# A change to a kernel

A Trainium2 kernel in raw Bass. Each change is traced through the code before it is run; then its result is given, and at the end why.

## The inputs

The reference program's inputs, by name, type and shape:

~~~text
x: float32 [8, 1024, 128]
adj: float32 [8, 1024, 1024]
L0_gnn_W_t: float32 [128, 128]
L0_gnn_b_t: float32 [128]
L0_gnn_W_h: float32 [128, 128]
L0_gnn_theta: float32 [128, 128]
L0_ffn_Wr: float32 [128, 8]
L0_ffn_W1s: float32 [128, 512]
L0_ffn_b1s: float32 [512]
L0_ffn_W2s: float32 [512, 128]
L0_ffn_b2s: float32 [128]
L0_ffn_W1p: float32 [8, 128, 512]
L0_ffn_b1p: float32 [8, 512]
L0_ffn_W2p: float32 [8, 512, 128]
L0_ffn_b2p: float32 [8, 128]
L1_gnn_W_lin: float32 [128, 128]
L1_gnn_b_lin: float32 [128]
L1_gnn_W_q: float32 [128, 128]
L1_gnn_W_k: float32 [128, 128]
L1_gnn_ln_g: float32 [128]
L1_gnn_ln_b: float32 [128]
L1_ffn_W_fx: float32 [512, 128]
L1_ffn_b_fx: float32 [512]
L1_ffn_W_x: float32 [512, 128]
L1_ffn_b_x: float32 [512]
L1_ffn_W_slice: float32 [64, 64]
L1_ffn_b_slice: float32 [64]
L1_ffn_temperature: float32 [1, 8, 1, 1]
L1_ffn_hy_in_w: float32 [1168, 512]
L1_ffn_hy_conv_w: float32 [640, 3]
L1_ffn_hy_conv_b: float32 [640]
L1_ffn_hy_dt_bias: float32 [8]
L1_ffn_hy_A_log: float32 [8]
L1_ffn_hy_D: float32 [8]
L1_ffn_hy_fcD_w: float32 [8, 512]
L1_ffn_hy_norm_w: float32 [512]
L1_ffn_hy_out_w: float32 [512, 512]
L1_ffn_out_w: float32 [128, 512]
L1_ffn_out_b: float32 [128]
~~~

## The kernel

This version passes the check below. Parts that the changes do not touch are left out, as marked.

~~~python
import concourse.bass as bass
from concourse import mybir
from contextlib import ExitStack
fp32 = mybir.dt.float32
fp32r = mybir.dt.float32r
ALU = mybir.AluOpType
ACT = mybir.ActivationFunctionType
AX = mybir.AxisListType
P = 128
B, N, D = 8, 1024, 128
T = N // P
HALF = 512
# ... lines 13 to 17 left out
G = 256
RT, ST = G // P, GS // P
# ... lines 20 to 22 left out
LEADING = 10
ROUTED = 2 * TOK // G + E_N - 1
# ... lines 25 to 29 left out
ROWS = E_N * CAP + E_N * G
NW, NR = 5, 9
i32, u32 = mybir.dt.int32, mybir.dt.uint32
class Chain:
    def __init__(self, eng, sem):
        self.eng, self.sem, self.base, self.n = eng, sem, 0, 0
    def at(self, base):
        self.base, self.n = base, 0
    def step(self, ins):
        ins.then_inc(self.sem, 1)
        self.n += 1
    def wait(self):
        self.eng.wait_ge(self.sem, self.base + self.n)
    def link(self, ins):
        self.step(ins)
        self.wait()
# ... lines 46 to 53 left out
def exists(i):
    return not isinstance(i, int) or i < B
def wait(eng, sem, value):
    if not isinstance(value, int) or value > 0:
        eng.wait_ge(sem, value)
def tiled(x):
    return x.rearrange("(t p) d -> p t d", p=P)
def transposes(pe, out, src, ident):
    last = []
    for t in range(T):
        mm = pe.transpose(out[:, t, :], src[:, t, :], ident[:, :])
        if t % 4 == 3:
            last.append(mm)
    return last
# ... lines 68 to 72 left out
        self.mean = [sb(f"mean{u}", [P, T]) for u in range(2)]
        self.ve = [sb(f"ve{u}", [P, T]) for u in range(2)]
        self.rstd = [sb(f"rstd{u}", [P, T]) for u in range(2)]
        self.var_ready, self.rstd_ready = sem("var_ready"), sem("rstd_ready")
        self.step = sem("norm_step")
    def stats(self, dve, x, i, u):
        chain = Chain(dve, self.step)
        chain.at(3 * i)
        st, sums = self.st, self.sums
        for t in range(T):
            ins = dve.bn_stats(st[:, t, :], x[:, t, :])
        chain.link(ins)
        dve.tensor_tensor(sums[:, :, :], st[:, :, 1:3], st[:, :, 4:6], ALU.add)
        chain.link(dve.tensor_tensor(self.dm[:, :], st[:, :, 1], st[:, :, 4], ALU.subtract))
        dve.tensor_scalar(self.mean[u][:, :], sums[:, :, 0], 0.5, None, ALU.mult)
        dve.scalar_tensor_tensor(out=self.dm2[:, :], in0=self.dm[:, :], scalar=0.25, in1=self.dm[:, :],
                                 op0=ALU.mult, op1=ALU.mult)
        chain.link(dve.tensor_scalar(self.var[:, :], sums[:, :, 1], 1.0 / D, LN_EPS, ALU.mult, ALU.add))
        dve.tensor_tensor(self.ve[u][:, :], self.var[:, :], self.dm2[:, :], ALU.add).then_inc(self.var_ready, 1)
    def power(self, pool, power, i, u):
        pool.wait_ge(self.var_ready, i + 1)
        pool.tensor_tensor(self.rstd[u][:, :], self.ve[u][:, :], power[:, 0:T], ALU.pow).then_inc(self.rstd_ready, 1)
    def apply(self, dve, x, xn, i, u):
        dve.wait_ge(self.rstd_ready, i + 1)
        for t in range(T):
            ins = dve.tensor_scalar(xn[:, t, :], x[:, t, :], self.mean[u][:, t:t + 1], self.rstd[u][:, t:t + 1],
                                    ALU.subtract, ALU.mult)
        return ins
# ... lines 101 to 112 left out
def front_stage(nc, x_in, x_mid, xT_all, sums, rows, ys, kept, adjT, W_t, b_t, W_h, theta, Wr, blobs, ident, results, x0, W3, next_w, gathered,
                done_sems):
    with ExitStack() as ctx:
        sb = lambda name, shape, dt=fp32: ctx.enter_context(nc.sbuf_tensor("a_" + name, shape, dt))
        ps = lambda name, shape: ctx.enter_context(nc.psum_tensor("a_" + name, shape, fp32))
        def sem(name):
            done_sems.append(ctx.enter_context(nc.semaphore("a_" + name)))
            return done_sems[-1]
        W = sb("W", [P, 3, D])
        bias = sb("bias", [P, D])
# ... lines 123 to 125 left out
        power = sb("power", [P, T])
# ... lines 127 to 130 left out
        first_i, first = sb("first_i", [P, E_N], i32), sb("first", [P, E_N])
        X = [sb(f"X{u}", [P, T, D]) for u in range(2)]
        R = [sb(f"R{u}", [P, T, D]) for u in range(2)]
        A = [sb(f"A{u}", [P, T * N]) for u in range(3)]
        xn, xnT = sb("xn", [P, T, D]), sb("xnT", [P, N])
# ... lines 136 to 138 left out
        shift = [sb(f"shift{k}", [P, T]) for k in range(2)]
# ... lines 140 to 143 left out
        O, E = sb("O", [P, T, D]), sb("E", [P, T, D])
        S = [[sb(f"S{u}{k}", [P, T, ROW]) for k in range(2)] for u in range(3)]
# ... lines 146 to 149 left out
        top = [sb(f"top{k}", [P, T]) for k in range(2)]
        best, gap, th = sb("best", [P, T]), sb("gap", [P, T]), sb("th", [P, T])
        both, upto, pos = sb("both", [P, E_N, T]), sb("upto", [P, E_N, T]), sb("pos", [P, E_N, T])
# ... lines 153 to 171 left out
        Y = [carve(0, (3 + u) * GS, [ST, D]) for u in range(3)]
# ... lines 173 to 179 left out
        TP = ps("TP", [P, T, P])
        DG = ps("DG", [P, N])
        FG = ps("FG", [P, 2, HALF])
        AG = ps("AG", [P, N])
        LG = FG[:, 0, 3 * D:3 * D + T * E_N].rearrange("p (t e) -> p t e", t=T)
# ... lines 185 to 189 left out
        w_loaded, consts = sem("w_loaded"), sem("consts")
        x_loaded = [sem(f"x_loaded{u}") for u in range(2)]
# ... lines 192 to 196 left out
        xn_ready, xnT_psum, xnT_ready = sem("xn_ready"), sem("xnT_psum"), sem("xnT_ready")
# ... lines 198 to 208 left out
        dve_step = sem("dve_step")
# ... lines 210 to 250 left out
            def load_x(i):
                wait(sp, xn_ready, i - 1)
                sp.dma_start(X[i % 2][:, :, :], tiled(x_in[i])).then_inc(x_loaded[i % 2], 16)
# ... lines 254 to 473 left out
            def logits(r):
                pe.wait_ge(x2T_ready, NH * r + NH)
                pe.wait_ge(H_ready, T * min(r + 3, B))
                for t in range(T):
                    mm = pe.matmul(LG[:, t, :], x2T[r % 2][:, t * P:(t + 1) * P], Wg[:, :], start=True, stop=True)
                mm.then_inc(logits_psum, 1)
# ... lines 480 to 593 left out
            def copy_xnT(i):
                for h in range(NH):
                    act.wait_ge(xnT_psum, NH * i + h + 1)
                    act.activation(xnT[:, half(h)], TP[:, 4 * h:4 * h + 4, :].rearrange("p t n -> p (t n)"),
                                   ACT.Copy).then_inc(xnT_ready, 1)
# ... lines 599 to 684 left out
        def _(dve):
# ... lines 686 to 693 left out
            def make_shift(n, k, i, done):
                dve.wait_ge(n.rstd_ready, i + 1)
                if i > 0:
                    if k == 0:
                        dve.wait_ge(xn_ready, i)
                    else:
                        dve.wait_ge(s_ready, 2 * i)
                dve.scalar_tensor_tensor(out=shift[k][:, :], in0=n.mean[i % 2][:, :], scalar=-1.0, in1=n.rstd[i % 2][:, :],
                                         op0=ALU.mult, op1=ALU.mult).then_inc(done, 1)
# ... lines 703 to 802 left out
            def read_y(g):
# ... lines 804 to 808 left out
                if is_routed(g):
# ... lines 810 to 812 left out
                    for t in range(RT):
                        ins = dve.tensor_scalar(Y[u][:, t, :], Y[u][:, t, :], rows_of(g)[:, t, D:D + 1], None, ALU.mult)
# ... lines 815 to 869 left out
HEADS, HD = 4, D // 4
# ... lines 871 to 874 left out
SIDE = {0: ("k1", 0), 1: ("q1", 0), 2: ("deg1", -1), 3: ("y0", -2), 5: ("y1", -2), 6: ("x0", 0), 7: ("x1", 0),
# ... lines 876 to 878 left out
def side_counts():
    order = [(what, 0) for what in ("xn0", "xn1", "q0", "k0")]
    for i in range(B + 2):
        for n in range(STEPS):
            what, shift = SIDE.get(n, (None, 0))
# ... lines 884 to 886 left out
def attention_gnn_stage(nc, x_in, ys, slots, kept, X, W, x_out, adjT, b_lin, ln_g, ln_b, ident, gathered,
                        done_sems):
    with ExitStack() as ctx:
        sb = lambda name, shape, dt=fp32: ctx.enter_context(nc.sbuf_tensor("c_" + name, shape, dt))
        ps = lambda name, shape: ctx.enter_context(nc.psum_tensor("c_" + name, shape, fp32))
        sem = lambda name: ctx.enter_context(nc.semaphore("c_" + name))
        bias, gain, shift = sb("bias", [P, D]), sb("gain", [P, D]), sb("shift", [P, D])
        ones = sb("ones", [P, HD])
        power = sb("power", [P, T * HEADS])
        AH = [sb(f"AH{r}", [P, HEADS, HALF]) for r in range(UNITS)]
        A = [sb(f"A{b}", [P, HALF]) for b in range(ADJ_BUFS)]
        Q, K = sb("Q", [P, N]), sb("K", [P, N])
        Y, R = sb("Y", [P, T, D]), sb("R", [P, T, D])
        Gt = [sb(f"G{k}", [P, T, D]) for k in range(2)]
        xnT, YT = sb("xnT", [P, N]), sb("YT", [P, N])
# ... lines 902 to 905 left out
        S = ps("S", [P, HEADS, HALF])
# ... lines 907 to 909 left out
        w_loaded, consts = sem("w_loaded"), sem("consts")
        x_loaded, r_loaded, stored = sem("x_loaded"), sem("r_loaded"), sem("stored")
        adj_loaded = [sem(f"adj_loaded{b}") for b in range(ADJ_BUFS)]
        norm_in = LayerNorm(lambda n, s: sb("i" + n, s), lambda n: sem("i" + n))
        norm_y = LayerNorm(lambda n, s: sb("y" + n, s), lambda n: sem("y" + n))
        pair_ready, x_ready, x_kept = sem("pair_ready"), sem("x_ready"), sem("x_kept")
        xn_ready = sem("xn_ready")
# ... lines 917 to 920 left out
        qk_ready, xs_ready = sem("qk_ready"), sem("xs_ready")
        y_psum, yT_ready, yg_ready = sem("y_psum"), sem("yT_ready"), sem("yg_ready")
        shifted, out_ready = sem("shifted"), sem("out_ready")
        dve_step = sem("dve_step")
        block = ctx.enter_context(nc.Block())
        full = side_counts()
        by_head = lambda a: a.rearrange("p t (h c) -> p t h c", h=HEADS)
        quarter = lambda a: a.rearrange("p (t n) -> p t n", n=P)
        flat = lambda a: a.rearrange("p t d -> p (t d)")
        row = lambda b: b.rearrange("(a n) -> a n", a=1).to_broadcast([P, D])
        cols = lambda half: slice(half * HALF, (half + 1) * HALF)
        tiles = lambda half: slice(half * 4, half * 4 + 4)
# ... lines 933 to 935 left out
        def _(sp):
# ... lines 937 to 944 left out
            def load_x(i):
                sp.wait_ge(side_full, full["xn1", i - 1])
                sp.dma_start(X[:, :, :], tiled(x_in[i])).then_inc(x_loaded, 16)
# ... lines 948 to 1100 left out
        def _(act):
            def copy_xnT(i, half):
                act.wait_ge(side_full, full[f"xn{half}", i])
                act.activation(xnT[:, cols(half)], M[:, :], ACT.Copy).then_inc(side_free, 1)
            def copy_qk(dst, i, name):
                act.wait_ge(side_full, full[name, i])
                act.activation(dst[:, cols(int(name[-1]))], M[:, :], ACT.Copy).then_inc(side_free, 1)
            def copy_Y(i, half):
                wait(act, side_full, full[f"y{half}", i - 1] if i > 0 else 0)
                act.wait_ge(y_psum, STEPS * i + T * half + T)
                act.activation(YT[:, cols(half)], YA[:, half, :], ACT.Copy).then_inc(yT_ready, 1)
            def copy_degrees(i, half):
# ... lines 1113 to 1117 left out
                act.activation(DS[:, :], DG[:, :], ACT.Copy).then_inc(ds_ready, 1)
            act.wait_ge(consts, 2)
# ... lines 1120 to 1124 left out
            for i in range(B + 2):
                for n in range(STEPS):
                    g = STEPS * i + n
                    if is_graph(i):
                        act.wait_ge(s_psum, g + 1)
                        wait(act, y_psum, g - UNITS + 1)
                        act.activation(AH[g % UNITS][:, :, :], S[:, :, :], ACT.Sigmoid, scale=HD ** -0.5).then_inc(att_ready, 1)
# ... lines 1132 to 1151 left out
        def _(dve):
            chain = Chain(dve, dve_step)
            dve.wait_ge(consts, 2)
# ... lines 1155 to 1160 left out
            def stats_x(i):
                dve.wait_ge(x_ready, i)
                norm_in.stats(dve, X, i - 1, (i - 1) % 2)
            def apply_x(i):
                dve.wait_ge(x_kept, 16 * i)
                norm_in.apply(dve, X, X, i - 1, (i - 1) % 2).then_inc(xn_ready, 1)
            def read_degrees(i, half):
                dve.wait_ge(side_full, full[f"deg{half}", i])
                found = M[:, :].rearrange("p (c h k) -> p c h k", c=4, h=HEADS)[:, :, :, 0]
                wait(dve, raw_ready, 2 * i + half - 1)
                dve.tensor_scalar(deg[:, tiles(half), :], found, 1.1754944e-38, None, ALU.max).then_inc(deg_ready, 1)
                dve.tensor_scalar(mask[:, tiles(half), :], found, 0.0, None, ALU.is_gt).then_inc(side_free, 1)
            def scale_X(i, half):
# ... lines 1174 to 1176 left out
                chain.link(dve.tensor_tensor(d[:, tiles(half), :], raw[:, tiles(half), :], mask[:, tiles(half), :], ALU.mult))
                if i > 0:
                    dve.wait_ge(y_psum, STEPS * (i - 1) + T + 4 * half + 4)
                dve.tensor_tensor(by_head(XT[:, tiles(half), :]), by_head(XR[:, tiles(half), :]),
                                  d[:, tiles(half), :].unsqueeze(3).to_broadcast([P, 4, HEADS, HD]),
                                  ALU.mult).then_inc(xs_ready, 1)
            def scale_Y(i, half):
                dve.wait_ge(side_full, full[f"y{half}", i])
                if half == 0:
                    wait(dve, stored, 16 * i)
                dve.tensor_tensor(by_head(Y[:, tiles(half), :]), by_head(quarter(M[:, :])),
                                  dis[i % 2][:, tiles(half), :].unsqueeze(3).to_broadcast([P, 4, HEADS, HD]),
                                  ALU.mult).then_inc(side_free, 1)
            def stats_y(i):
                dve.wait_ge(side_free, full["y1", i])
                norm_y.stats(dve, Y, i, i % 2)
            def gain_Y(i):
                for t in range(T):
                    ins = dve.scalar_tensor_tensor(out=Y[:, t, :], in0=Y[:, t, :], scalar=norm_y.mean[i % 2][:, t:t + 1],
                                                   in1=gain[:, :], op0=ALU.subtract, op1=ALU.mult)
                ins.then_inc(yg_ready, 1)
            def finish(i):
# ... lines 1199 to 1201 left out
                for t in range(T):
                    ins = dve.scalar_tensor_tensor(out=Y[:, t, :], in0=Y[:, t, :], scalar=norm_y.rstd[i % 2][:, t:t + 1],
                                                   in1=R[:, t, :], op0=ALU.mult, op1=ALU.add)
                ins.then_inc(out_ready, 1)
            def leak(a):
                return dve.scalar_tensor_tensor(out=a, in0=a, scalar=0.01, in1=a, op0=ALU.mult, op1=ALU.max)
            def leak_qk(dst, i, name):
                dve.wait_ge(side_free, full[name, i])
                leak(dst[:, cols(int(name[-1]))]).then_inc(qk_ready, 1)
            def make_X(i, half):
                if i == 0:
                    dve.wait_ge(w_loaded, 48)
                dve.wait_ge(side_full, full[f"x{half}", i])
                wait(dve, xs_ready, 2 * i)
                dve.tensor_tensor(XR[:, tiles(half), :], quarter(M[:, :]), bias[:, :].unsqueeze(1).to_broadcast([P, 4, D]),
                                  ALU.add).then_inc(side_free, 1)
                dve.wait_ge(side_free, full[f"x{half}", i])
                chain.step(leak(flat(XR[:, tiles(half), :])))
# ... lines 1220 to 1243 left out
                    if n == (6 if i == 0 else 4) and is_graph(i + 1):
                        apply_x(i + 1)
                    if n == 5 and is_graph(i - 2):
                        stats_y(i - 2)
                    if n == 8 and is_graph(i - 2):
                        gain_Y(i - 2)
                    if n == 9 and is_graph(i - 2):
                        finish(i - 2)
                    if n == 12 and is_graph(i + 1):
                        leak_qk(Q, i + 1, "q0")
                    if n == 14 and is_graph(i + 1):
                        leak_qk(K, i + 1, "k0")
                    if n == 15 and is_graph(i):
                        scale_X(i, 0)
SH, SP_, G_N = 8, 64, 64
INNER = SH * SP_
KT = INNER // P
NS = 64
CONV_K = 3
IN_PROJ = 2 * INNER + 2 * NS + 2 * SH
LAG = 4
SW_BUFS = 6
def slicing_stage(nc, x_in, W_x, b_xT, W_sliceT, b_slice, temperature, W_fxT, b_fx, ident, SWT, ST, scratch):
    with ExitStack() as ctx:
# ... lines 1268 to 1545 stand in the diff
def hydra_stage(nc, in_wT, conv_w, conv_b, dt_bias, A_log, Dp, fcD_wT, norm_w, hy_out_wT, out_wT, dA_rows, ident, ST, M):
    with ExitStack() as ctx:
        sb = lambda name, shape, dt=fp32: ctx.enter_context(nc.sbuf_tensor("h_" + name, shape, dt))
        sem = lambda name: ctx.enter_context(nc.semaphore("h_" + name))
        inw = sb("inw", [P, KT * IN_PROJ])
        in_w = inw[:, :].rearrange("p (k j) -> p k j", k=KT)
        outw = sb("outw", [P, KT, INNER])
        foldw = sb("foldw", [P, KT, D])
        cw, cb = sb("cw", [P, KT, CONV_K]), sb("cb", [P, KT])
        cwn, cbn = sb("cwn", [NS, 2, CONV_K]), sb("cbn", [NS, 2])
        fcD, Dc, nw = sb("fcD", [P, KT, SH]), sb("Dc", [P, KT]), sb("nw", [P, KT])
        dtb, A = sb("dtb", [DTS, 1]), sb("A", [DTS, 1])
        power, ones = sb("power", [P, B]), sb("ones", [P, P])
        diag = sb("diag", [P, G_N])
        XC = sb("XC", [P, KT, ROWS_ALL])
        Z = sb("Z", [P, KT, ROWS_ALL])
        BC = sb("BC", [NS, 2, ROWS_ALL])
        TH = [sb(f"TH{u}", [P, ROWS_ALL]) for u in range(2)]
        dts = TH[1][0:DTS, :]
        m2, rstd = sb("m2", [P, B]), sb("rstd", [P, B])
        tmp = [M[0:DTS, k * ROWS_ALL:(k + 1) * ROWS_ALL] for k in range(6)]
        dA = tmp[5]
        decay = M[:, :].rearrange("p (j b l) -> p j b l", j=DTS, b=BP)
        mix = M[:, 0:SH * BP * G_N].rearrange("p (h b l) -> p h b l", h=SH, b=BP)
        reach = inw[:, 0:DTS * BP * G_N].rearrange("p (j b l) -> p j b l", j=DTS, b=BP)
        OT = inw[:, 0:KT * ROWS_ALL].rearrange("p (k r) -> p k r", k=KT)
        xtok = ST[:, :, :, :].rearrange("p k b g -> p (k b g)").rearrange("p (b c) -> p b c", b=BP)
        YN = ST[:, :, :, :].rearrange("p k b g -> p k (b g)")
# ... lines 1574 to 1578 left out
        dve_step = sem("dve_step")
# ... lines 1580 to 1586 left out
        LOADS = 15
        POOL_CONST, POOL_ENDS, POOL_RSTD = 2, 4, 5
        @block.sync
        def _(sp):
            def load(dst, src):
                sp.dma_start(dst, src).then_inc(loaded, 16)
# ... lines 1593 to 1595 left out
            load(cw[:, :, :], conv_w[0:INNER, :].rearrange("(k p) t -> p k t", p=P))
            load(cwn[:, :, :], conv_w[INNER:INNER + 2 * NS, :].rearrange("(k p) t -> p k t", p=NS))
            load(cb[:, :], conv_b[:, 0:KT])
            load(cbn[:, :], conv_b[0:NS, KT:KT + 2])
            for h in range(2):
                load(dtb[h * SH:(h + 1) * SH, :], col(dt_bias))
                load(A[h * SH:(h + 1) * SH, :], col(A_log))
# ... lines 1603 to 1605 left out
            for dst, src in ((outw, hy_out_wT), (foldw, out_wT)):
                sp.dma_start(dst[:, :, :], src.rearrange("(k p) j -> p k j", p=P)).then_inc(later, 16)
# ... lines 1608 to 1612 left out
            for q in range(2):
                sp.dma_start(decay[q * G_N:(q + 1) * G_N, :, :, :],
                             by_pair[q:q + 1, :, :, :].to_broadcast([G_N, DTS, BP, G_N])).then_inc(decay_loaded, 16)
        @block.gpsimd
        def _(pool):
            pool.memset(power[:, :], -0.5).then_inc(pool_done, 1)
            pool.memset(ones[:, :], 1.0).then_inc(pool_done, 1)
            pool.wait_ge(decay_loaded, 32)
            pool.memset(decay[:, 0:SH, :, 0:1], 0.0).then_inc(pool_done, 1)
            pool.memset(decay[:, SH:DTS, :, G_N - 1:G_N], 0.0).then_inc(pool_done, 1)
            pool.wait_ge(dve_done, DVE_VAR)
            pool.tensor_tensor(rstd[:, :], m2[:, :], power[:, :], ALU.pow).then_inc(pool_done, 1)
        @block.tensor
        def _(pe):
            pe.wait_ge(loaded, 16 * LOADS)
# ... lines 1628 to 1632 left out
            for k in range(KT):
                project(K_[k][:, :], INNER + k * P, P)
            project(K_[4][0:NS, :], 2 * INNER, NS)
            project(K_[5][0:NS, :], 2 * INNER + NS, NS)
            project(K_[6][0:DTS, :], 2 * INNER + 2 * NS, DTS)
            for k, bank in enumerate((7, 0, 1, 2)):
# ... lines 1639 to 1642 left out
            for b in range(BP):
                if b >= 2:
                    pe.wait_ge(act_done, ACT_XTOK + b - 2)
                for k in range(KT):
                    mm = pe.transpose(K_[5 + b % 2][:, k * P:(k + 1) * P], XC[:, k, b * P:(b + 1) * P], ident[:, :])
                mm.then_inc(pe_done, 1)
            pe.wait_ge(dve_done, DVE_C)
            for b in range(B):
                cols = slice(b * G_N, (b + 1) * G_N)
                q = b % 2 * G_N
                mm = pe.matmul(K_[4][q:q + G_N, b // 2 * G_N:(b // 2 + 1) * G_N], BC[:, 0, cols], BC[:, 1, cols],
# ... lines 1654 to 1669 left out
            for k in range(KT):
                for q in range(2):
                    h = 2 * k + q
                    for b in range(B):
                        part = slice(b % 2 * G_N, (b % 2 + 1) * G_N)
                        at = (k % 2 * BP + b // 2) * G_N
# ... lines 1676 to 1690 left out
            for b in range(B):
                bank = (4 + b) % 8
                for k in range(KT):
                    for q in range(2):
                        part = slice(q * SP_, (q + 1) * SP_)
# ... lines 1696 to 1699 left out
        def _(act):
            act.wait_ge(loaded, 16 * LOADS)
            def tanh_half(out, src):
                act.activation(out, src, ACT.Tanh, scale=0.5).then_inc(act_done, 1)
            act.activation(A[:, :], A[:, :], ACT.Exp).then_inc(act_done, 1)
# ... lines 1705 to 1714 left out
            act.activation(tmp[1], tmp[1], ACT.Exp, scale=-1.0).then_inc(act_done, 1)
# ... lines 1716 to 1734 left out
            for b in range(B):
                act.wait_ge(pe_done, PE_M + b)
                act.activation(M[:, b * KT * D:(b + 1) * KT * D], K_[(4 + b) % 8][:, :], ACT.Copy,
                               scale=rstd[:, b:b + 1]).then_inc(act_done, 1)
            act.wait_ge(act_done, ACT_M + B - 1)
        @block.vector
        def _(dve):
            chain = Chain(dve, dve_step)
# ... lines 1743 to 1747 left out
            for w in (cw[:, :, :], cb[:, :], cwn[:, :, :], cbn[:, :]):
                ins = dve.tensor_scalar(w, w, 0.5, None, ALU.mult)
# ... lines 1750 to 1792 left out
            for lo, step in ((0, 1), (half, -1)):
                r, d = inw[:, lo:lo + half], M[:, lo:lo + half]
                ins = dve.tensor_tensor_scan(r[:, ::step], d[:, ::step], r[:, ::step], 0.0, ALU.mult, ALU.add)
            link(ins)
            dve.wait_ge(pe_done, PE_G)
            for j in range(DTS):
                ins = dve.tensor_tensor(reach[:, j, :, :], reach[:, j, :, :],
# ... lines 1800 to 1807 left out
            for k, bank in enumerate((7, 0, 1, 2)):
                link(dve.scalar_tensor_tensor(out=XC[:, k, :], in0=K_[bank][:, :], scalar=Dc[:, k:k + 1], in1=XC[:, k, :],
                                              op0=ALU.add, op1=ALU.mult))
                for odd in range(2):
                    part = XC[:, k, :].rearrange("p (b q l) -> p b q l", b=BP, q=2)[:, :, odd, :]
                    y = K_[3 + k // 2 * 2 + odd][:, k % 2 * BP * G_N:(k % 2 + 1) * BP * G_N]
                    ins = dve.tensor_tensor(part, y.rearrange("p (b l) -> p b l", b=BP), part, ALU.add)
# ... lines 1815 to 1822 left out
def deslicing_stage(nc, x_in, x_out, out_b, SWT, M):
    with ExitStack() as ctx:
        sb = lambda name, shape, dt=fp32: ctx.enter_context(nc.sbuf_tensor("o_" + name, shape, dt))
        sem = lambda name: ctx.enter_context(nc.semaphore("o_" + name))
        bias = sb("bias", [P, D])
        R = [sb(f"R{u}", [P, T, D]) for u in range(2)]
# ... lines 1829 to 1834 left out
        def _(sp):
# ... lines 1836 to 1838 left out
            def body(i, u, first, last):
                sp.wait_ge(summed, 2 * i + 2)
                sp.dma_start(tiled(x_out[i]), R[u][:, :, :]).then_inc(stored, 16)
                if exists(i + 2):
                    sp.wait_ge(stored, 16 * i + 16)
                    load(i + 2, u)
# ... lines 1845 to 1860 left out
        def _(dve):
            def body(i, u, first, last):
                dve.wait_ge(r_loaded[u], 8 * (i - u) + (32, 16)[u])
                dve.tensor_tensor(R[u][:, :, :], R[u][:, :, :], bias[:, :].unsqueeze(1).to_broadcast([P, T, D]),
                                  ALU.add).then_inc(summed, 1)
                dve.wait_ge(out_psum, i + 1)
                dve.wait_ge(summed, 2 * i + 1)
                dve.tensor_tensor(R[u][:, :, :], R[u][:, :, :], OUT[u][:, :, :], ALU.add).then_inc(summed, 1)
            over_batches(dve, body)
def graph_transformer(nc, x, adjT, g0_W_t, g0_b_t, g0_W_h, g0_theta, Wr, expert_blobs,
# ... lines 1871 to 1882 left out
    with ExitStack() as ctx:
        ident = ctx.enter_context(nc.sbuf_tensor("ident", [P, P], fp32))
# ... lines 1885 to 1896 left out
        ST = ctx.enter_context(nc.sbuf_tensor("ST", [P, KT, B, G_N], fp32))
# ... lines 1898 to 1926 left out
def kernel(**inputs):
# ... lines 1928 to 1933 left out
    for i, a in enumerate(laid_out({name: _np.asarray(v) for name, v in inputs.items()})):
        a = _np.ascontiguousarray(a)
        arrays[f"in_{i}_dram"] = a
        args.append(nc.dram_tensor(f"in_{i}_dram", a.shape, _mybir.dt.from_np(a.dtype), kind="ExternalInput").ap())
# ... lines 1938 to 1941 left out
~~~

## The check

Each version is built for the chip and then run in the instruction-level simulator with its race detector on. The run must end, and the outputs must be finite and agree with the reference within bounds. A version can fail by a data race, a semaphore race, a deadlock, NaN or inf, wrong values, a read of memory that it has not written, or a refusal by the build. The simulator fills memory that was never written with NaN and refuses most reads of bytes that still belong to an earlier tile.

## Change 1, to the kernel above

~~~diff
--- before.py
+++ after.py
@@ -1268,278 +1268,273 @@
         sb = lambda name, shape, dt=fp32: ctx.enter_context(nc.sbuf_tensor("s_" + name, shape, dt))
         ps = lambda name, shape: ctx.enter_context(nc.psum_tensor("s_" + name, shape, fp32))
         sem = lambda name: ctx.enter_context(nc.semaphore("s_" + name))
-        wx = scratch[0:SP_, 0:SH * P].rearrange("c (h d) -> c h d", h=SH)
-        bx = scratch[0:SP_, SH * P:2 * SH * P].rearrange("c (h d) -> c h d", h=SH)
-        bxc, wsl = sb("bxc", [SP_, SH]), sb("wsl", [SP_, G_N])
-        bsl, temp = sb("bsl", [P, G_N]), sb("temp", [P, SH])
-        Wc, bias = sb("Wc", [P, INNER]), sb("bias", [P, INNER])
-        wfx, bfx = sb("wfx", [P, INNER]), sb("bfx", [1, INNER])
+        LAST = D - 1
+        wx = scratch[0:SP_ + 1, 0:SH * P].rearrange("c (h d) -> c h d", h=SH)
+        wlast = scratch[:, SH * P:SH * P + INNER]
+        bxc, wsl = sb("bxc", [SP_, SH]), sb("wsl", [SP_ + 1, G_N])
+        temp = sb("temp", [P, SH])
+        Wc, wfx = sb("Wc", [P, INNER]), sb("wfx", [P, INNER])
         power = sb("power", [P, T])
         X = ST[:, 0:KT // 2, :, :].rearrange("p k b g -> p (k b g)").rearrange("p (t d) -> p t d", t=T)
-        xn = [sb(f"xn{u}", [P, T, D + 1]) for u in range(2)]
+        xn = [sb(f"xn{u}", [P, T, D]) for u in range(2)]
         xnT = [sb(f"xnT{u}", [P, N]) for u in range(2)]
         SW = [sb(f"SW{k}", [P, SH, G_N]) for k in range(SW_BUFS)]
         top = [sb(f"top{u}", [P, SH]) for u in range(2)]
         total, inv = sb("total", [P, SH]), [sb(f"inv{u}", [P, SH]) for u in range(2)]
         sn = sb("sn", [P, KT])
-        xs = ST[:, KT // 2:KT, :, :].rearrange("p k b g -> p (k b g)")[:, 0:KT * (D + 1)].rearrange("p (k d) -> p k d", k=KT)
-        snT = sb("snT", [1, KT, B, P])
+        xs = ST[:, KT // 2:KT, :, :].rearrange("p k b g -> p (k b g)")[:, 0:KT * D].rearrange("p (k d) -> p k d", k=KT)
         XST = scratch[:, 0:KT * B * P].rearrange("p (k b j) -> p k b j", k=KT, b=B)
-        shift = [sb(f"shift{u}", [P, T]) for u in range(2)]
         TP = ps("TP", [P, T, P])
         LG = [ps(f"LG{u}", [P, INNER]) for u in range(2)]
-        XS = ps("XS", [P, KT, 256])
+        XS = [ps(f"XS{u}", [P, KT, D]) for u in range(2)]
         SP_T = [ps(f"SPT{u}", [P, KT, P]) for u in range(2)]
-        shift_ready = sem("shift_ready")
         w_loaded, consts, x_loaded = sem("w_loaded"), sem("consts"), sem("x_loaded")
         norm_in = LayerNorm(sb, sem)
         xn_ready, xnT_psum, xnT_ready = sem("xn_ready"), sem("xnT_psum"), sem("xnT_ready")
-        lg_psum, lg_read, centred = sem("lg_psum"), sem("lg_read"), sem("centred")
+        folded, fold_psum, Wc_ready, wfx_ready = sem("folded"), sem("fold_psum"), sem("Wc_ready"), sem("wfx_ready")
+        lg_psum, lg_out, centred = sem("lg_psum"), sem("lg_out"), sem("centred")
+        temp_ready = sem("temp_ready")
         top_ready, exp_ready, inv_ready, sw_ready = sem("top_ready"), sem("exp_ready"), sem("inv_ready"), sem("sw_ready")
         sw_used, swT_ready = sem("sw_used"), sem("swT_ready")
         xs_ready, xsT_psum, xsT_ready, st_psum, st_ready = (
             sem("xs_ready"), sem("xsT_psum"), sem("xsT_ready"), sem("st_psum"), sem("st_ready"))
         dve_step = sem("dve_step")
         block = ctx.enter_context(nc.Block())
-        LOADS = 7
-        SETUP_STEPS = 4
-        def over_graphs(body):
-            for i in range(B):
-                body(i, i % 2, i == 0, i == B - 1)
+        LOADS = 8
+        CONSTS = 6
+        st_banks = [TP[:, 0:4, :], TP[:, 4:8, :], XS[0][:, :, :], XS[1][:, :, :]]
         @block.sync
         def _(sp):
             row = lambda b, parts: b.rearrange("(a n) -> a n", a=1).to_broadcast([parts, b.shape[0]])
-            sp.dma_start(wx, W_x.rearrange("(h c) d -> c h d", c=SP_)).then_inc(w_loaded, 16)
+            def load_x(i):
+                if i > 0:
+                    sp.wait_ge(xn_ready, 2 * i)
+                sp.dma_start(X[:, :, :], tiled(x_in[i])).then_inc(x_loaded, 16)
+            sp.dma_start(wx[0:SP_, :, :], W_x.rearrange("(h c) d -> c h d", c=SP_)).then_inc(w_loaded, 16)
+            load_x(0)
             sp.dma_start(bxc[:, :], b_xT).then_inc(w_loaded, 16)
-            sp.dma_start(wsl[:, :], W_sliceT).then_inc(w_loaded, 16)
-            sp.dma_start(bsl[:, :], row(b_slice, P)).then_inc(w_loaded, 16)
+            sp.dma_start(wsl[0:SP_, :], W_sliceT).then_inc(w_loaded, 16)
+            sp.dma_start(wsl[SP_:SP_ + 1, :], row(b_slice, 1)).then_inc(w_loaded, 16)
             sp.dma_start(temp[:, :], row(temperature.rearrange("a h b c -> (a h b c)"), P)).then_inc(w_loaded, 16)
-            sp.dma_start(wfx[:, :], W_fxT).then_inc(w_loaded, 16)
-            sp.dma_start(bfx[:, :], row(b_fx, 1)).then_inc(w_loaded, 16)
-            def load_x(i):
-                wait(sp, xn_ready, T * i)
-                sp.dma_start(X[:, :, :], tiled(x_in[i])).then_inc(x_loaded, 16)
-            for i in range(B):
+            sp.dma_start(wfx[0:LAST, :], W_fxT[0:LAST, :]).then_inc(w_loaded, 16)
+            sp.dma_start(wfx[LAST:P, :], row(b_fx, 1)).then_inc(w_loaded, 16)
+            sp.dma_start(wlast[0:LAST, :], W_fxT[LAST:P, :].to_broadcast([LAST, INNER])).then_inc(w_loaded, 16)
+            for i in range(1, B):
                 load_x(i)
         @block.gpsimd
         def _(pool):
             pool.memset(power[:, :], -0.5).then_inc(consts, 1)
-            pool.memset(top[0][:, :], -1.0)
+            pool.memset(top[0][:, :], -1.0).then_inc(consts, 1)
             for u in range(2):
-                pool.memset(xn[u][:, :, D:D + 1], 1.0).then_inc(consts, 1)
+                pool.memset(xn[u][:, :, LAST:D], 1.0).then_inc(consts, 1)
+            pool.wait_ge(consts, 4)
+            pool.memset(wx[SP_:SP_ + 1, :, 0:LAST], 0.0).then_inc(consts, 1)
+            pool.memset(wx[SP_:SP_ + 1, :, LAST:P], 1.0).then_inc(consts, 1)
+            pool.wait_ge(consts, CONSTS)
+            norm_in.power(pool, power, 0, 0)
             pool.wait_ge(dve_step, 2)
-            pool.wait_ge(consts, 3)
-            pool.tensor_tensor(temp[:, :], temp[:, :], top[0][:, :], ALU.pow).then_inc(consts, 1)
-            norm_in.power(pool, power, 0, 0)
+            pool.tensor_tensor(temp[:, :], temp[:, :], top[0][:, :], ALU.pow).then_inc(temp_ready, 1)
             def centre(i, t):
-                k = (T * i + t) % SW_BUFS
-                pool.wait_ge(top_ready, T * i + t + 1)
+                n = T * i + t
+                k = n % SW_BUFS
+                pool.wait_ge(top_ready, n + 1)
+                pool.wait_ge(lg_out, n + 1)
                 pool.tensor_tensor(SW[k][:, :, :], SW[k][:, :, :], top[t % 2][:, :].unsqueeze(2).to_broadcast([P, SH, G_N]),
                                    ALU.subtract).then_inc(centred, 1)
             def scale(i, t):
-                k = (T * i + t) % SW_BUFS
-                pool.wait_ge(inv_ready, T * i + t + 1)
+                n = T * i + t
+                k = n % SW_BUFS
+                pool.wait_ge(inv_ready, n + 1)
                 pool.tensor_tensor(SW[k][:, :, :], SW[k][:, :, :], inv[t % 2][:, :].unsqueeze(2).to_broadcast([P, SH, G_N]),
                                    ALU.mult).then_inc(sw_ready, 1)
-            def body(i, u, first, last):
+            for i in range(B):
                 for t in range(T):
                     centre(i, t)
-                    if t == 0:
-                        if not first:
-                            scale(i - 1, T - 1)
-                    else:
+                    if t > 0:
                         scale(i, t - 1)
-                    if t == 1 and not last:
-                        norm_in.power(pool, power, i + 1, 1 - u)
-                if last:
-                    scale(i, T - 1)
-            over_graphs(body)
+                    elif i > 0:
+                        scale(i - 1, T - 1)
+                    if t == 2 and i + 1 < B:
+                        norm_in.power(pool, power, i + 1, (i + 1) % 2)
+            scale(B - 1, T - 1)
         @block.tensor
         def _(pe):
-            pe.wait_ge(w_loaded, 16 * LOADS)
-            pe.wait_ge(consts, 3)
-            for h in range(SH):
-                pe.matmul(LG[0][:, h * G_N:(h + 1) * G_N], wx[:, h, :], wsl[:, :], start=True, stop=True)
-            pe.wait_ge(dve_step, 1)
-            for h in range(SH):
-                mm = pe.matmul(LG[1][:, h * G_N:(h + 1) * G_N], bx[:, h, :], wsl[:, :], start=True, stop=True)
-            mm.then_inc(lg_psum, 1)
-            def xn_transposes(i, u):
-                pe.wait_ge(xn_ready, T * i + T)
-                wait(pe, xsT_ready, i - 1)
-                transposes(pe, TP, xn[u][:, :, 0:D], ident)[-1].then_inc(xnT_psum, 1)
-            def logits(i, u, t):
+            def fold():
+                pe.wait_ge(w_loaded, 16 * LOADS)
+                pe.wait_ge(consts, CONSTS)
+                pe.wait_ge(folded, 1)
+                for h in range(SH):
+                    mm = pe.matmul(LG[0][:, h * G_N:(h + 1) * G_N], wx[:, h, :], wsl[:, :], start=True, stop=True)
+                mm.then_inc(fold_psum, 1)
+            def xn_transposes(i):
+                pe.wait_ge(xn_ready, 2 * i + 2)
+                if i >= 2:
+                    pe.wait_ge(xsT_ready, i - 1)
+                transposes(pe, TP, xn[i % 2], ident)[-1].then_inc(xnT_psum, 1)
+            def logits(i, t):
+                n = T * i + t
                 if t == 0:
                     pe.wait_ge(xnT_ready, i + 1)
-                if t >= 2:
-                    pe.wait_ge(lg_read, T * i + t)
-                else:
-                    pe.wait_ge(lg_read, T * i + t) if not isinstance(i, int) or i > 0 else pe.wait_ge(lg_read, 1)
-                pe.matmul(LG[t % 2][:, :], xnT[u][:, t * P:(t + 1) * P], Wc[:, :], start=True, stop=True).then_inc(lg_psum, 1)
-            def use(i, u, t, first=False):
+                if n == 0:
+                    pe.wait_ge(Wc_ready, 1)
+                if n >= 2:
+                    pe.wait_ge(lg_out, n - 1)
+                    pe.wait_ge(top_ready, n - 1)
+                pe.matmul(LG[t % 2][:, :], xnT[i % 2][:, t * P:(t + 1) * P], Wc[:, :], start=True, stop=True).then_inc(lg_psum, 1)
+            def use(i, t):
                 n = T * i + t
                 pe.wait_ge(sw_ready, n + 1)
-                if t == 0:
-                    wait(pe, xs_ready, i)
-                flat = SW[(T * i + t) % SW_BUFS][:, :, :].rearrange("p h g -> p (h g)")
+                if t == 0 and i >= 2:
+                    pe.wait_ge(xs_ready, i - 1)
+                flat = SW[n % SW_BUFS][:, :, :].rearrange("p h g -> p (h g)")
                 for k in range(KT):
-                    pe.matmul(XS[:, k, 0:D + 1], flat[:, k * P:(k + 1) * P], xn[u][:, t, :], start=(t == 0 and k % 2 == 0),
-                              stop=(t == T - 1 and k % 2 == 1))
-                wait(pe, swT_ready, n - 1)
+                    pe.matmul(XS[i % 2][:, k, :], flat[:, k * P:(k + 1) * P], xn[i % 2][:, t, :], start=(t == 0 and k == 0),
+                              stop=(t == T - 1 and k == KT - 1))
+                if n >= 2:
+                    pe.wait_ge(swT_ready, n - 1)
                 for k in range(KT):
                     mm = pe.transpose(SP_T[t % 2][:, k, :], flat[:, k * P:(k + 1) * P], ident[:, :])
                 mm.then_inc(sw_used, 1)
             def xs_transposes(i):
                 pe.wait_ge(xs_ready, i + 1)
-                if exists(i + 1):
-                    pe.wait_ge(xnT_ready, i + 2)
+                pe.wait_ge(xnT_ready, min(i + 2, B))
                 for k in range(KT):
-                    pe.transpose(TP[:, k, :], xs[:, k, 0:D], ident[:, :])
-                for k in range(KT):
-                    mm = pe.transpose(TP[0:1, KT + k, :], xs[:, k, D:D + 1], ident[:, :])
+                    mm = pe.transpose(TP[:, k, :], xs[:, k, :], ident[:, :])
                 mm.then_inc(xsT_psum, 1)
             def slice_tokens():
                 pe.wait_ge(xsT_ready, B)
+                pe.wait_ge(wfx_ready, 1)
                 for k in range(KT):
-                    outs = []
+                    out = st_banks[k].rearrange("p a n -> p (a n)")
                     for q in range(2):
-                        out = (TP[:, 0:4, :], TP[:, 4:8, :], XS[:, 0:2, :], XS[:, 2:4, :])[k].rearrange("p a n -> p (a n)")
-                        outs.append(out[q * SP_:(q + 1) * SP_, :].rearrange("p (b g) -> p b g", b=B))
-                    for q, out in enumerate(outs):
                         heads, cols = slice((2 * k + q) * SP_, (2 * k + q + 1) * SP_), slice(q * G_N, (q + 1) * G_N)
-                        pe.matmul(out, wfx[:, heads], XST[:, k, :, cols], start=True, stop=False)
-                    for q, out in enumerate(outs):
-                        heads, cols = slice((2 * k + q) * SP_, (2 * k + q + 1) * SP_), slice(q * G_N, (q + 1) * G_N)
-                        mm = pe.matmul(out, bfx[:, heads], snT[:, k, :, cols], start=False, stop=True)
+                        mm = pe.matmul(out[q * SP_:(q + 1) * SP_, :].rearrange("p (b g) -> p b g", b=B), wfx[:, heads],
+                                       XST[:, k, :, cols], start=True, stop=True)
                     mm.then_inc(st_psum, 1)
-            def body(i, u, first, last):
+            fold()
+            xn_transposes(0)
+            for i in range(B):
                 for t in range(T):
-                    logits(i, u, t)
+                    logits(i, t)
                     if t >= LAG:
-                        use(i, u, t - LAG)
-                    elif not first:
-                        use(i - 1, 1 - u, t - LAG + T)
-                    if t == 4 and not first:
+                        use(i, t - LAG)
+                    elif i > 0:
+                        use(i - 1, t - LAG + T)
+                    if t == 5 and i > 0:
                         xs_transposes(i - 1)
-                    if t == 6 and not last:
-                        xn_transposes(i + 1, 1 - u)
-                if last:
-                    for t in range(T - LAG, T):
-                        use(i, u, t)
-                    xs_transposes(i)
-                    slice_tokens()
-            xn_transposes(0, 0)
-            over_graphs(body)
+                    if t == 6 and i + 1 < B:
+                        xn_transposes(i + 1)
+            for t in range(T - LAG, T):
+                use(B - 1, t)
+            xs_transposes(B - 1)
+            slice_tokens()
         @block.scalar
         def _(act):
-            def copy_xnT(i, u):
+            def copy_xnT(i):
                 act.wait_ge(xnT_psum, i + 1)
-                act.activation(xnT[u][:, :], TP[:, :, :].rearrange("p t n -> p (t n)"), ACT.Copy).then_inc(xnT_ready, 1)
+                act.activation(xnT[i % 2][:, :], TP[:, :, :].rearrange("p t n -> p (t n)"), ACT.Copy).then_inc(xnT_ready, 1)
+            def copy_logits(n):
+                act.wait_ge(lg_psum, n + 1)
+                if n >= SW_BUFS:
+                    act.wait_ge(sw_used, n + 1 - SW_BUFS)
+                act.activation(SW[n % SW_BUFS][:, :, :], LG[n % 2][:, :].rearrange("p (h g) -> p h g", h=SH),
+                               ACT.Copy).then_inc(lg_out, 1)
             def copy_swT(i, t):
                 act.wait_ge(sw_used, T * i + t + 1)
                 act.activation(SWT[:, i, t, :, :], SP_T[t % 2][:, :, :], ACT.Copy).then_inc(swT_ready, 1)
             def copy_xsT(i):
                 act.wait_ge(xsT_psum, i + 1)
-                act.activation(XST[:, :, i, :], TP[:, 0:KT, :], ACT.Copy)
-                act.activation(snT[:, :, i, :], TP[0:1, KT:2 * KT, :], ACT.Copy).then_inc(xsT_ready, 1)
+                act.activation(XST[:, :, i, :], TP[:, 0:KT, :], ACT.Copy).then_inc(xsT_ready, 1)
             def copy_st(k):
                 act.wait_ge(st_psum, k + 1)
-                src = (TP[:, 0:4, :], TP[:, 4:8, :], XS[:, 0:2, :], XS[:, 2:4, :])[k].rearrange("p a n -> p (a n)")
-                act.activation(ST[:, k, :, :], src.rearrange("p (b g) -> p b g", b=B), ACT.Copy).then_inc(st_ready, 1)
-            def exponent(i, t):
-                act.wait_ge(centred, T * i + t + 1)
-                act.activation(SW[(T * i + t) % SW_BUFS][:, :, :], SW[(T * i + t) % SW_BUFS][:, :, :], ACT.Exp).then_inc(exp_ready, 1)
-            def apply(i, u, tiles):
-                act.wait_ge(shift_ready, i + 1)
-                for t in tiles:
-                    act.activation(xn[u][:, t, 0:D], X[:, t, :], ACT.Identity, bias=shift[u][:, t:t + 1],
-                                   scale=norm_in.rstd[u][:, t:t + 1]).then_inc(xn_ready, 1)
-            def body(i, u, first, last):
+                act.activation(ST[:, k, :, :], st_banks[k].rearrange("p a n -> p (a n)").rearrange("p (b g) -> p b g", b=B),
+                               ACT.Copy).then_inc(st_ready, 1)
+            def exponent(n):
+                act.wait_ge(centred, n + 1)
+                act.activation(SW[n % SW_BUFS][:, :, :], SW[n % SW_BUFS][:, :, :], ACT.Exp).then_inc(exp_ready, 1)
+            copy_xnT(0)
+            copy_logits(0)
+            for i in range(B):
                 for t in range(T):
-                    exponent(i, t)
+                    n = T * i + t
                     if t >= LAG:
                         copy_swT(i, t - LAG)
-                    elif not first:
+                    elif i > 0:
                         copy_swT(i - 1, t - LAG + T)
-                    if t == 4 and not first:
+                    exponent(n)
+                    if n + 1 < T * B:
+                        copy_logits(n + 1)
+                    if t == 5 and i > 0:
                         copy_xsT(i - 1)
-                    if t in (3, 4, 5) and not last:
-                        apply(i + 1, 1 - u, ((0, 1, 2), (3, 4, 5), (6, 7))[t - 3])
-                    if t == 6 and not last:
-                        copy_xnT(i + 1, 1 - u)
-                if last:
-                    for t in range(T - LAG, T):
-                        copy_swT(i, t)
-                    copy_xsT(i)
-                    for k in range(KT):
-                        copy_st(k)
-            apply(0, 0, range(T))
-            copy_xnT(0, 0)
-            over_graphs(body)
+                    if t == 6 and i + 1 < B:
+                        copy_xnT(i + 1)
+            for t in range(T - LAG, T):
+                copy_swT(B - 1, t)
+            copy_xsT(B - 1)
+            for k in range(KT):
+                copy_st(k)
         @block.vector
         def _(dve):
-            def norm_x(i, u):
+            by_head = lambda a: a.rearrange("p (h g) -> p h g", h=SH)
+            chain = Chain(dve, dve_step)
+            def norm_x(i):
                 dve.wait_ge(x_loaded, 16 * i + 16)
-                norm_in.stats(dve, X, i, u)
-            def make_shift(i, u):
+                norm_in.stats(dve, X, i, i % 2)
+            def apply(i, part):
                 dve.wait_ge(norm_in.rstd_ready, i + 1)
-                dve.scalar_tensor_tensor(out=shift[u][:, :], in0=norm_in.mean[u][:, :], scalar=-1.0, in1=norm_in.rstd[u][:, :],
-                                         op0=ALU.mult, op1=ALU.mult).then_inc(shift_ready, 1)
-            chain = Chain(dve, dve_step)
-            dve.wait_ge(w_loaded, 16 * LOADS)
-            chain.link(dve.tensor_copy(bx, bxc[:, :].unsqueeze(2).to_broadcast([SP_, SH, P])))
-            chain.link(dve.tensor_scalar(temp[:, :], temp[:, :], 1e-6, None, ALU.max))
-            norm_x(0, 0)
-            make_shift(0, 0)
-            dve.wait_ge(consts, 4)
-            dve.wait_ge(lg_psum, 1)
-            by_head = lambda a: a.rearrange("p (h g) -> p h g", h=SH)
-            over_slices = temp[:, :].unsqueeze(2).to_broadcast([P, SH, G_N])
-            dve.tensor_tensor(by_head(Wc[:, :]), by_head(LG[0][:, :]), over_slices, ALU.mult)
-            chain.link(dve.tensor_tensor(by_head(bias[:, :]), by_head(LG[1][:, :]),
-                                         bsl[:, :].unsqueeze(1).to_broadcast([P, SH, G_N]), ALU.add))
-            chain.link(dve.tensor_tensor(by_head(bias[:, :]), by_head(bias[:, :]), over_slices, ALU.mult))
-            dve.sem_inc(lg_read, 1)
-            def lift(i, t):
-                n, k = T * i + t, (T * i + t) % SW_BUFS
-                dve.wait_ge(lg_psum, n + 2)
-                wait(dve, sw_used, n + 1 - SW_BUFS)
-                dve.tensor_tensor(SW[k][:, :, :], by_head(LG[t % 2][:, :]), by_head(bias[:, :]), ALU.add).then_inc(lg_read, 1)
-                dve.wait_ge(lg_read, n + 2)
-                wait(dve, centred, n - 1)
-                dve.tensor_reduce(top[t % 2][:, :], SW[k][:, :, :], AX.X, ALU.max).then_inc(top_ready, 1)
-            def invert(i, t):
-                n, k = T * i + t, (T * i + t) % SW_BUFS
+                u = i % 2
+                for t in part:
+                    ins = dve.tensor_scalar(xn[u][:, t, 0:LAST], X[:, t, 0:LAST], norm_in.mean[u][:, t:t + 1],
+                                            norm_in.rstd[u][:, t:t + 1], ALU.subtract, ALU.mult)
+                ins.then_inc(xn_ready, 1)
+            def lift(n):
+                dve.wait_ge(lg_psum, n + 1)
+                if n >= 2:
+                    dve.wait_ge(centred, n - 1)
+                dve.tensor_reduce(top[n % 2][:, :], by_head(LG[n % 2][:, :]), AX.X, ALU.max).then_inc(top_ready, 1)
+            def invert(n):
                 dve.wait_ge(exp_ready, n + 1)
-                wait(dve, inv_ready, n)
-                chain.link(dve.tensor_reduce(total[:, :], SW[k][:, :, :], AX.X, ALU.add))
-                wait(dve, sw_ready, n - 1)
-                dve.reciprocal(inv[t % 2][:, :], total[:, :]).then_inc(inv_ready, 1)
+                if n > 0:
+                    dve.wait_ge(inv_ready, n)
+                chain.link(dve.tensor_reduce(total[:, :], SW[n % SW_BUFS][:, :, :], AX.X, ALU.add))
+                if n >= 2:
+                    dve.wait_ge(sw_ready, n - 1)
+                dve.reciprocal(inv[n % 2][:, :], total[:, :]).then_inc(inv_ready, 1)
             def slice_sums(i):
                 dve.wait_ge(sw_used, T * i + T)
-                wait(dve, xsT_psum, i)
-                chain.link(dve.tensor_scalar(sn[:, :], XS[:, :, D], 1e-5, None, ALU.add))
+                if i > 0:
+                    dve.wait_ge(xsT_psum, i)
+                chain.link(dve.tensor_scalar(sn[:, :], XS[i % 2][:, :, LAST], 1e-5, None, ALU.add))
                 chain.link(dve.reciprocal(sn[:, :], sn[:, :]))
-                dve.tensor_tensor(xs[:, :, :], XS[:, :, 0:D + 1], sn[:, :].unsqueeze(2).to_broadcast([P, KT, D + 1]),
+                dve.tensor_tensor(xs[:, :, :], XS[i % 2][:, :, :], sn[:, :].unsqueeze(2).to_broadcast([P, KT, D]),
                                   ALU.mult).then_inc(xs_ready, 1)
-            def body(i, u, first, last):
-                chain.at(SETUP_STEPS if first else T * i + 2 * (i - 1) - 1 + SETUP_STEPS)
+            dve.wait_ge(w_loaded, 16 * LOADS)
+            chain.link(dve.tensor_tensor(wx[0:SP_, :, 0:LAST], wx[0:SP_, :, 0:LAST],
+                                         wx[0:SP_, :, LAST:P].to_broadcast([SP_, SH, LAST]), ALU.subtract))
+            chain.link(dve.tensor_scalar(temp[:, :], temp[:, :], 1e-6, None, ALU.max))
+            dve.tensor_copy(wx[0:SP_, :, LAST], bxc[:, :]).then_inc(folded, 1)
+            norm_x(0)
+            dve.tensor_tensor(wfx[0:LAST, :], wfx[0:LAST, :], wlast[0:LAST, :], ALU.subtract).then_inc(wfx_ready, 1)
+            apply(0, range(4))
+            apply(0, range(4, T))
+            dve.wait_ge(temp_ready, 1)
+            dve.wait_ge(fold_psum, 1)
+            dve.tensor_tensor(by_head(Wc[:, :]), by_head(LG[0][:, :]), temp[:, :].unsqueeze(2).to_broadcast([P, SH, G_N]),
+                              ALU.mult).then_inc(Wc_ready, 1)
+            for i in range(B):
                 for t in range(T):
-                    lift(i, t)
-                    if t == LAG - 1 and not first:
+                    n = T * i + t
+                    if t == LAG and i > 0:
                         slice_sums(i - 1)
-                    if t > 0:
-                        invert(i, t - 1)
-                    elif not first:
-                        invert(i - 1, T - 1)
-                    if t == 1 and not last:
-                        norm_x(i + 1, 1 - u)
-                    if t == 3 and not last:
-                        make_shift(i + 1, 1 - u)
-                if last:
-                    invert(i, T - 1)
-                    slice_sums(i)
-            over_graphs(body)
+                    lift(n)
+                    if n > 0:
+                        invert(n - 1)
+                    if t == 1 and i + 1 < B:
+                        norm_x(i + 1)
+                    if t in (4, 5) and i + 1 < B:
+                        apply(i + 1, range(4 * (t - 4), 4 * (t - 4) + 4))
+            invert(T * B - 1)
+            slice_sums(B - 1)
 ROWS_ALL = B * G_N
 BP = B // 2
 DTS = 2 * SH
~~~

### Trace

1. Hunks in order.
- Buffers: `wx` grows to 65 partitions of `scratch`. `wlast` is `scratch` columns 1024..1535. `bx`, `bsl`, `bias`, `bfx`, `snT` and `shift` go. `xn` narrows to 128 columns. `XS` becomes two tensors of [P,4,128].
- Semaphores: `folded`, `fold_psum`, `Wc_ready`, `wfx_ready`, `lg_out`, `temp_ready` are new; `lg_read`, `shift_ready` go.
- sync: eight weight loads, `load_x` gated by `xn_ready` 2i.
- gpsimd: six constants, `temp_ready`, `centre` waits on `lg_out` too.
- tensor: one `fold`, `XS[i % 2]`, no `bfx` matmul.
- scalar: `copy_logits` added, `apply` removed.
- vector: folding, `apply` moved here, `lift` reduces straight from `LG`.

2. Does the algebra hold? Normalised rows sum to zero, so x_127 = -sum of the others. Columns 0..126 of `wx` become W_d - W_127, column 127 becomes `bxc`, and row 64 is 0 there and 1 in column 127, against `wsl` row 64 = `b_slice`. Thus Wc row 127 is b_x·wsl + b_slice, which `xn` column 127 = 1 multiplies. `temp` scales every row, bias included, as before. For `wfx`, rows 0..126 lose row 127, row 127 is `b_fx`, and `xs` column 127 is norm/(norm+1e-5), the old `snT` factor. It is equal up to rounding.

3. Setup writers. `wx` rows 0..63 come from DMA (w_loaded 128 is all eight loads), then the linked subtract, then `tensor_copy(...).then_inc(folded, 1)`. The broadcast column is overwritten only after the link. Row 64 comes from Pool memsets starting at partition 64. Constants: power 1, top 1, xn 2, wx 2 = 6 = `CONSTS`. `fold` waits for 128, 6 and `folded`. All 65 rows have writers. Pool's `dve_step` 2 is the fold link and the max link. The pow reads `top[0]`, whose first overwrite in `lift(0)` is behind `temp_ready`.

4. Could Pool and Vector deadlock in setup? Pool runs `power(0)`, which needs `var_ready` from `norm_x(0)`. Vector reaches that after waits on loads and its own chain only. `apply(0)` needs `rstd_ready` 1, and `temp_ready` follows. It closes.

5. PSUM space: TP 2 banks, LG 2, XS 2, SPT 2, total 8. The XS tensors are 2 KiB each. SBUF shrinks by `snT` and others.

6. XS accumulation. Only t=0,k=0 has `start`. PSUM's page says that clears the bank's bits and the other k, in disjoint columns, then overwrite. At t=1 all bits are set and add. `use(i,0)` for i=2 waits `xs_ready` 1, which is `slice_sums(0)`; for i=7 it waits 6, which is `slice_sums(5)`. While Vector reads `XS[(i-1)%2]`, the tensor engine writes the other bank.

7. LG reuse. `logits(0)` waits `Wc_ready`, so the product has read LG[0]. n=1 takes untouched LG[1]. n=2 waits `lg_out` 1 and `top_ready` 1: both readers of tile 0. n=63 waits 62 of each, i.e. tile 61. Correct.

8. Who orders the two readers of LG? `copy_logits(n)` and `lift(n)` both wait `lg_psum` n+1 and nothing separates them. Both are reads, so no bytes can differ by order. The Trainium skill's PSUM page, however, says Scalar and Vector reads of one bank and quadrant at once raise `PSUM_COLLISION` on silicon. A detector that counts read against read would report this at tile 0. Whether the simulator's does is not shown; this stays an open risk.

9. SW slots. `copy_logits(6)` waits `sw_used` 1, tile 0's use; tile 63 waits 58, tile 57 in the same slot 3. The use follows scale, invert and exp. Centre waits `lg_out` n+1, exp waits centred, the sum waits exp, scale waits inv. `top[n%2]` is rewritten after `centred` n-1, `inv` after `sw_ready` n-1, and `total` after `inv_ready` n. All good.

10. Does `apply(i+1)` overwrite `xn` still used by graph i-1? Tile 7 of i-1 is used at the tensor engine's t=3 of i. Vector runs `slice_sums(i-1)` at t=4 first, waiting `sw_used` 8i. For i=1 that is 8, before `xn[0]` is rewritten. At i=0 `xn[1]` is fresh. X: `load_x(1)` waits 2, both halves of `apply(0)`; `load_x(7)` waits 14. One load is in flight at a time.

11. TP. `xn_transposes(1)` has no `xsT_ready` wait, but `logits(0,0)` had waited `xnT_ready` 1, so `copy_xnT(0)` is done. `xs_transposes(0)` at i=1 waits `xnT_ready` 2. `xn_transposes(2)` waits `xsT_ready` 1. The last `xs_transposes(7)` waits `min(9,8)` = 8. `xnT[1]` is rewritten for graph 3 only after graph 1's logits, earlier on the same in-order tensor queue.

12. Deadlock, middle trip i=3. At t=4 Vector waits `sw_used` 24, supplied at the tensor engine's t=3. `use` of tile n-4 waits `sw_ready` n-3: Pool reaches it after centre(n-3); exp(n-4) is in Scalar's step n-4. Scalar's step n needs `sw_used` n-3, from the tensor engine's step n after `logits(n)`, whose `lg_out` n-1 came in Scalar's step n-3. `copy_logits(n+1)` needs `logits(n+1)` and `sw_used` n-4. At t=5 the tensor engine posts `xsT_psum` before `logits(6)`, so Scalar's `copy_logits` then `copy_xsT` proceeds. At t=6 `xn_transposes(4)` needs Vector's t=4,5 applies, whose rstd comes from Pool's t=2 after Vector's t=1 stats. After it `logits(7)` releases Scalar, then `copy_xnT`. `swT_ready` m-1 is copy m-2, Scalar step m+2, already free. No cycle.

13. Overlays. Is `wlast` overwritten too soon? `copy_xsT(0)` writes columns 1024.. for k=1, behind `xsT_psum`, behind `xs_ready`, posted by Vector after the `wfx` subtract. VectorE is strict FIFO, with several linked waits between. `wx` was read by `fold` earlier on the tensor queue. `xs` occupies ST k=2 only, and `slice_sums(i)` waits `xsT_psum` i before rewriting it. `copy_st` writes X and xs areas after all reads. The old buffers' later use has no leftover.

14. Final matmuls: `wfx_ready` and `xsT_ready` 8 are waited. Outputs at partitions 0 and 64, one bank, 512 columns, `start=True` in disjoint quadrants. `st_psum` increments after q=1, and the next k uses another bank. XS banks were read before `xs_ready` 8. The final bank reads are legal.

15. Weighing: data order, counts and algebra close. The riskiest data access is `apply(i+1)` on `xn`, closed by `dve.wait_ge(sw_used, T * i + T)` in the preceding `slice_sums`. The only remaining exposure is step 8, a read-read bank overlap without data hazard, whose detection by the check is uncertain. The forecast is a pass, with a data race report on a bank conflict as the alternative.

Verdict before the run: it passes the check (chance of passing: 77 in 100).

### Result

The version failed with a data race.

~~~text
PsumBankConflict: PSUM bank conflict (core 0): Activation READ(s_LG0) and the earlier DVE READ(s_LG0) both use PSUM bank 2, partitions 0-31, and nothing orders them: the earlier instruction is DVE instruction #1764 and engine Activation is only synchronized with DVE instructions through #1763.
Prior Instruction I-16381 : DVE TensorReduce wait:S[s_lg_psum]>=1 out=[dt.float32@s_top0_set:[[8, 128], [1, 8]]] in=[dt.float32@s_LG0_set:[[512, 128], [64, 8], [1, 64]]] op=AluOpType.max axis=AxisListType.X  update:S[s_top_ready]++1
Current Instruction I-15861 : ACT Activation wait:S[s_lg_psum]>=1 out=[dt.float32@s_SW0_set:[[512, 128], [1, 512]]] in=[dt.float32@s_LG0_set:[[512, 128], [1, 512]], 0, 1, 0] func=ActivationFunctionType.Copy  update:S[s_lg_out]++1
~~~

## Trying a fix

Step 8 found this: DVE TensorReduce #1764 is `lift(0)`, the Activation is `copy_logits(0)`, both released by `lg_psum` 1 on `s_LG0`, bank 2. Activation knows DVE only through #1763. One reader must await the other; `copy_logits` awaiting `top_ready` serves every tile.

~~~diff
--- before.py
+++ after.py
@@ -1436,4 +1436,5 @@
             def copy_logits(n):
                 act.wait_ge(lg_psum, n + 1)
+                act.wait_ge(top_ready, n + 1)
                 if n >= SW_BUFS:
                     act.wait_ge(sw_used, n + 1 - SW_BUFS)
~~~

Each copy now follows its tile's reduction, and `logits(n + 2)` still waits for both readers. The new risk is a cycle: `copy_logits(n + 1)` needs `lift(n + 1)`, which follows `invert(n - 1)` and thus only `exponent(n - 1)`, already issued. At t=4 `slice_sums` needs `sw_used` 8i, posted at the tensor engine's t=3 without that copy. The other banks look ordered, so a pass is likely; a hidden second fault remains possible. Chance of passing: 87 in 100.

The patched version passed the check.

The pass confirms that a `top_ready` wait before the copy orders the two readers and that no wait cycle follows; a chip was not tried. The patch cures the fault and keeps the change. It gives up the overlap of a tile's copy with its max, and makes the `top_ready` waits in `centre` and `logits` redundant, since `lg_out` now implies them. Mending `lift` with an `lg_out` wait looks possible too, but was not run.

## Why change 1 failed

The rule is on the Trainium skill's PSUM page: two engines on one bank and quadrant need an order, even for two reads. Before the change, DVE was the only reader of `LG` in the loop: its `tensor_tensor` moved `LG` plus `bias` into `SW`, and the max read `SW`.

A chip can be harmed too, when the two reads overlap in time: that page measured a ScalarE read with a VectorE read on one bank and quadrant raising `PSUM_COLLISION` on 20 of 20 executes, mostly with wrong data. This kernel on a chip: not run.

The trace in hindsight. Step 8 named the exact pair and cited the page. Its "Both are reads, so no bytes can differ by order" holds when one read follows the other, in either order; it does not cover two reads that overlap on a chip. The step then left the detector's behaviour open as "not shown"; the run settled that it counts such a pair.

Step 15 is false where it calls the pair "a read-read bank overlap without data hazard": by the same page the overlap itself can give the readers wrong data. Its forecast of a pass was wrong too.

Step 7 is right about its own question: both readers finish before a later matmul reuses the bank. It does not order the readers against each other. Step 9's slot counts hold, and the patched version relies on both steps.

To carry over. When a change lets a second engine access a PSUM bank and quadrant, even at other columns and even only to read, look for a wait or a chain of waits that orders the two engines' accesses against each other. Two waits on the same producer increment do not give that order by themselves, even though neither engine writes.
